# A change to a kernel

A Trainium2 kernel in raw Bass for eight cores. Each change is traced through the code before it is run; then its result is given, and at the end why.

## The inputs

From the reference program:

~~~python
kernel_name = 'mk_sandwich_d1_jaxref_r8_811da1'
~~~

The reference program's inputs, by name, type and shape, before any split over the cores:

~~~text
L0_attn_x: float32 [4, 1024, 128]
L0_attn_w_attn: float32 [384, 128]
L0_attn_b_attn: float32 [384]
L0_attn_w_proj: float32 [128, 128]
L0_attn_b_proj: float32 [128]
L0_attn_w_assign: float32 [64, 128]
L0_ffn_ln1_g: float32 [128]
L0_ffn_ln1_b: float32 [128]
L0_ffn_w_qkv: float32 [128, 384]
L0_ffn_b_qkv: float32 [384]
L0_ffn_w_o: float32 [128, 128]
L0_ffn_b_o: float32 [128]
L0_ffn_ln2_g: float32 [128]
L0_ffn_ln2_b: float32 [128]
L0_ffn_gate_w: float32 [128, 8]
L0_ffn_gate_b: float32 [8]
L0_ffn_W1: float32 [8, 128, 512]
L0_ffn_b1: float32 [8, 512]
L0_ffn_W2: float32 [8, 512, 128]
L0_ffn_b2: float32 [8, 128]
~~~

## The kernel

This version passes the check below. Parts that the changes do not touch are left out, as marked.

~~~python
import struct
from typing import Callable
from dataclasses import dataclass
import concourse.bass as bass
from concourse import mybir
from contextlib import ExitStack
P = 128
B, T, C = 4, 1024, 128
CORES = 8
OWN = B * T // CORES
H, D = 16, 8
HG, J = 4, 4
NT, NOWN = T // P, OWN // P
NCL, GS = 64, 32
NTPC = T // NCL
NCPG = GS // NTPC
NG = T // GS
E, DFF = 8, 512
FC = DFF // P
TK = T + NCL
PARTS = 3
PAIRS = [(1, 3), (1, 2), (1, 1), (2, 1), (3, 1), (2, 2)]
ROWS = len(PAIRS) * D
KROWS = ROWS + PARTS
MASKS = 64
MAX0, MAX1 = MASKS + ROWS, MASKS + KROWS
NOCT = P // NTPC
KSPAN = (NG // 2 - 1) * NCPG + GS
TABS = 8 + GS + 2 * KSPAN + NCL + NOCT
HW = 32
SCALE = float(D) ** -0.5
EPS = 1e-5
NEG = -1e30
TWO_ONES = struct.unpack("f", struct.pack("I", 0x3F803F80))[0]
fp32 = mybir.dt.float32
bf16 = mybir.dt.bfloat16
ALU = mybir.AluOpType
ACT = mybir.ActivationFunctionType
AX = mybir.AxisListType
LN_AND_EXP = 6
def over(ap, n, axis=1):
    a = ap.unsqueeze(axis)
    s = list(a.shape)
    s[axis] = n
    return a.broadcast_to(s)
class Chain:
    def __init__(self, eng, sem, n=0):
        self.eng, self.sem, self.n = eng, sem, n
    def __call__(self, ins):
        self.n += 1
        ins.then_inc(self.sem, 1)
        self.eng.wait_ge(self.sem, self.n)
class Buffers:
    pass
def program(nc, A, out):
    ctx = ExitStack()
    v = Buffers()
    with ctx:
        def sb(name, shape, dt=fp32):
            return ctx.enter_context(nc.sbuf_tensor(name, shape, dt))
        v.sem = lambda name: ctx.enter_context(nc.semaphore(name))
        dram = lambda name, shape: nc.dram_tensor(name, shape, bf16, kind="Internal").ap()
# ... lines 63 to 66 left out
        v.ps = ctx.enter_context(nc.psum_tensor("ps", [P, 8, 512], fp32))
# ... lines 68 to 71 left out
        v.hT = sb("hT", [P, T])
# ... lines 73 to 80 left out
        def carve(n):
            place[0] += n
            return work[:, place[0] - n:place[0]]
# ... lines 84 to 92 left out
        v.wp, v.wo = sb("wp", [P, C]), sb("wo", [P, C])
        v.bprow, v.borow = sb("bprow", [P, C]), sb("borow", [P, C])
# ... lines 95 to 97 left out
        v.QF2, v.QR2, v.KF2, v.KR2 = (sb(n, [P, 512]) for n in ("QF2", "QR2", "KF2", "KR2"))
        v.Qp2, v.Kp2 = (sb(n, [P, PARTS, 512], bf16) for n in ("Qp2", "Kp2"))
# ... lines 100 to 104 left out
        def table(n):
            place[0] += n
            return tabs[:, place[0] - n:place[0]]
        v.tabs = tabs
        v.cols, v.qtab, v.ktab, v.ctab, v.ind = (table(n) for n in (8, GS, 2 * KSPAN, NCL, NOCT))
        (v.BQ1, v.BK1, v.BQ2, v.BK2, v.G1, v.B1, v.G2, v.B2) = range(8)
# ... lines 111 to 125 left out
        v.Y = v.was
# ... lines 127 to 137 left out
        v.stored_q2, v.stored_k2 = v.sem("query_parts2_stored"), [v.sem(f"key_parts2_half{h}_stored") for h in range(2)]
# ... lines 139 to 145 left out
            def _(sp):
                for stage in stages:
                    stage.sync(sp)
            @block.scalar
            def _(act):
                for stage in stages:
                    stage.scalar(act)
            @block.gpsimd
            def _(pool):
                for stage in stages:
                    stage.gpsimd(pool)
            @block.vector
            def _(dve):
                for stage in stages:
                    stage.vector(dve)
            @block.tensor
            def _(pe):
                for stage in stages:
                    stage.tensor(pe)
# ... lines 165 to 171 left out
def nothing(eng):
    pass
def row_stats(dve, chain, v, src, n):
    for t in range(n):
        last = dve.bn_stats(v.stat[:, t, :], src(t))
    chain(last)
    for t in range(n):
        last = dve.bn_aggr(v.mv[:, t, :], v.stat[:, t, :])
    return last
def bank(v, i, n=2):
    return v.ps[:, i:i + n, :].rearrange("p a n -> p (a n)")
def keep_busy(pe, v, i, n):
    for _ in range(n):
        pe.matmul(v.ps[:, i, :], v.fill[:, 0:P], v.fill[:, :], start=True, stop=True)
def sliding(ap, at, n, step, width):
    a = ap[:, at:at + width]
    return bass.AP(a.tensor, a.offset, [a.ap[0], [step, n], [1, width]])
def inverse_root(act, logged, n, log, out, variance, eps, scale=1.0):
    act.activation(log, variance, ACT.Ln, bias=eps[:, 0:1], scale=scale).then_inc(logged, 1)
    act.wait_ge(logged, n)
    return act.activation(out, log, ACT.Exp, scale=-0.5)
def prepare1(A, v):
    S = {n: v.sem(f"p1_{n}") for n in (
# ... lines 195 to 199 left out
    KC = v.KF[:, T:TK]
# ... lines 201 to 217 left out
    def store(eng, n):
        for a in range(PARTS):
            eng.wait_ge(ready["q", a], n + 1)
            store_part(eng, v.q1_dram[n], 0, a, v.Qp[:, a, cols(n)]).then_inc(v.q_stored[n], 16)
            eng.wait_ge(ready["k", a], n + 1)
            store_part(eng, v.k1_dram[n], 1, a, v.Kp[:, a, cols(n)]).then_inc(v.k_stored[n], 16)
    def copy_query_masks(act, g):
        first = 0 if g else 1
        act.activation(v.Qst[0:MASKS, 0, g, first:J], over(v.Qst[0:MASKS, 0, 0, 0, :], J - first), ACT.Copy)
    def copy_key_masks(act, g):
        first = 0 if g else 1
        act.activation(v.Kst[0:MASKS, g, first:J].bitcast(fp32), over(v.Kst[0:MASKS, 0, 0, :].bitcast(fp32), J - first),
                       ACT.Copy).then_inc(v.masked0, 1)
    def scalar(act):
        v.load_tables(act)
        for n in range(2):
            act.wait_ge(S["aggr"], n + 1)
            inverse_root(act, S["log"], n + 1, v.small[:, 0, n * 4:n * 4 + 4], v.small[:, 1, n * 4:n * 4 + 4],
                         v.mv[:, n * 4:n * 4 + 4, 1], v.eps).then_inc(S["root"], 1)
            act.wait_ge(S["turned"], n + 1)
            act.activation(v.hT[:, cols(n)], v.ps[:, n, :], ACT.Copy).then_inc(S["hT"], 1)
            if n == 0:
                act.dma_start(v.Qst[0:MASKS, 1].rearrange("p g j n -> p (g j) n"), over(qm[:, cols(1)], H)).then_inc(v.masked, 16)
        act.wait_ge(v.mask_loaded, 32)
        copy_query_masks(act, 0)
        for n in range(2):
            act.wait_ge(S["qf"], n + 1)
            act.activation(v.Qp[:, 0, cols(n)], v.QF[:, cols(n)], ACT.Copy).then_inc(ready["q", 0], 1)
            act.wait_ge(S["kf"], n + 1)
            act.activation(v.Kp[:, 0, cols(n)], v.KF[:, cols(n)], ACT.Copy).then_inc(ready["k", 0], 1)
            if n == 0:
                act.wait_ge(S["shifted"], 1)
                act.activation(v.wT[:, :], v.sm[:, :], ACT.Exp).then_inc(S["ex"], 1)
                copy_key_masks(act, 0)
            else:
                act.wait_ge(S["cx_ps"], 1)
                act.activation(v.cxT[:, :].rearrange("p (a c) -> p a c", a=2), over(v.ps[:, 1, 0:NCL], 2), ACT.Copy)\
                   .then_inc(S["cx"], 1)
            act.wait_ge(S["qr"], n + 1)
            act.activation(v.Qp[:, 1, cols(n)], v.QR[:, cols(n)], ACT.Copy).then_inc(ready["q", 1], 1)
            act.wait_ge(S["kr"], n + 1)
            act.activation(v.Kp[:, 1, cols(n)], v.KR[:, cols(n)], ACT.Copy).then_inc(ready["k", 1], 1)
        for a in range(PARTS):
            act.wait_ge(v.kc_ready, a + 1)
# ... lines 262 to 270 left out
    def gpsimd(pool):
        chain = Chain(pool, S["const"])
        chain(pool.memset(v.Vst[:, :, :, D:HW], 0.0))
        chain(pool.memset(v.Vcl[:, :, :], 0.0))
        chain(pool.memset(v.Vst[:, :, :, D:D + 1], 1.0))
        chain(pool.memset(v.Vcl[0:64, :, D:D + 1], 1.0))
        chain(pool.memset(v.Vcl[64:P, :, HW + D:HW + D + 1], 1.0))
        pool.wait_ge(S["values"], 1)
    def vector(dve):
        chain = Chain(dve, S["chain"])
# ... lines 281 to 283 left out
        for n in range(2):
# ... lines 285 to 289 left out
            for t in half:
                last = dve.bn_aggr(v.mv[:, t, :], v.stat[:, t, :])
            last.then_inc(S["aggr"], 1)
            dve.wait_ge(S["root"], n + 1)
            for t in half:
                dve.tensor_scalar(v.XN[:, t, :], v.X[:, t, :], v.mv[:, t, 0:1], v.small[:, 1, t:t + 1],
                                  ALU.subtract, ALU.mult).then_inc(S["norm"], 1)
        dve.wait_ge(S["was"], 16)
        dve.wait_ge(S["norm"], NT)
        chain(dve.tensor_tensor(v.was[:, :, :], v.was[:, :, :], v.XN[:, :, :], ALU.mult))
        dve.tensor_reduce(v.lg[:, :], v.was[:, :, :], AX.X, ALU.add).then_inc(S["lg"], 1)
        def value_q(n):
            dve.wait_ge(S["q_ps"], n + 1)
            dve.scalar_tensor_tensor(grouped(v.QF[:, cols(n)]), grouped(v.ps[:, 2 + n, :]), v.cols[:, v.BQ1:v.BQ1 + 1],
                                     over(v.qtab, NG // 2), ALU.add, ALU.mult).then_inc(S["qf"], 1)
        def value_k(n):
            dve.wait_ge(S["k_ps"], n + 1)
            dve.scalar_tensor_tensor(grouped(v.KF[:, cols(n)]), grouped(v.ps[:, 4 + n, :]), v.cols[:, v.BK1:v.BK1 + 1],
                                     sliding(v.ktab, n * KSPAN, NG // 2, NCPG, GS), ALU.add, ALU.mult).then_inc(S["kf"], 1)
        def rest_q(n):
            dve.wait_ge(ready["q", 0], n + 1)
            dve.wait_ge(S["qf"], n + 1)
            dve.tensor_tensor(v.QR[:, cols(n)], v.QF[:, cols(n)], v.Qp[:, 0, cols(n)], ALU.subtract).then_inc(S["qr"], 1)
        def rest_k(n):
            dve.wait_ge(ready["k", 0], n + 1)
            dve.wait_ge(S["kf"], n + 1)
            dve.tensor_tensor(v.KR[:, cols(n)], v.KF[:, cols(n)], v.Kp[:, 0, cols(n)], ALU.subtract).then_inc(S["kr"], 1)
        def last_q(n):
            dve.wait_ge(ready["q", 1], n + 1)
            dve.wait_ge(S["qr"], n + 1)
            dve.tensor_tensor(v.Qp[:, 2, cols(n)], v.QR[:, cols(n)], v.Qp[:, 1, cols(n)], ALU.subtract)\
               .then_inc(ready["q", 2], 1)
        def last_k(n):
            dve.wait_ge(ready["k", 1], n + 1)
            dve.wait_ge(S["kr"], n + 1)
            dve.tensor_tensor(v.Kp[:, 2, cols(n)], v.KR[:, cols(n)], v.Kp[:, 1, cols(n)], ALU.subtract)\
               .then_inc(ready["k", 2], 1)
# ... lines 327 to 374 left out
    def tensor(pe):
# ... lines 376 to 378 left out
        for n in range(2):
            for t in range(n * 4, n * 4 + 4):
                pe.wait_ge(S["norm"], t + 1)
                last = pe.transpose(v.ps[:, n, t % 4 * C:t % 4 * C + C], v.XN[:, t, :], v.ident[:, :])
            last.then_inc(S["turned"], 1)
# ... lines 384 to 386 left out
            pe.wait_ge(S["w1"], 16)
            pe.wait_ge(S["hT"], n + 1)
            pe.matmul(v.ps[:, 2 + n, :], v.w1[:, 0:C], v.hT[:, cols(n)], start=True, stop=True).then_inc(S["q_ps"], 1)
            pe.matmul(v.ps[:, 4 + n, :], v.w1[:, C:2 * C], v.hT[:, cols(n)], start=True, stop=True).then_inc(S["k_ps"], 1)
        for t in range(NT):
            last = pe.matmul(v.ps[:, 6 + t // 4, t % 4 * C:t % 4 * C + C], v.hT[:, t * P:t * P + P],
# ... lines 393 to 400 left out
        last.then_inc(S["cx_ps"], 1)
        pe.wait_ge(S["kf"], 1)
        pe.wait_ge(S["cx"], 1)
        pe.matmul(v.ps[:, 4, 0:NCL], v.w1[:, C:2 * C], v.cxT[:, 0:NCL], start=True, stop=True)
        pe.matmul(v.ps[:, 4, P:2 * P], v.cxT[:, :], v.w1[:, 2 * C:3 * C], start=True, stop=True).then_inc(S["ck"], 1)
        pe.wait_ge(S["qf"], 2)
        keep_busy(pe, v, 3, 36)
    return Stage(sync, scalar, gpsimd, vector, tensor)
STACKED = slice(MASKS, MASKS + ROWS)
STACKED_MAXIMA = [slice(64 * i + ROWS, 64 * i + KROWS) for i in range(2)]
def head_rows(dram, gs):
    return dram[gs.start * J * D:gs.stop * J * D].rearrange("(j d) i n -> (d i) j n", d=D)
def load_queries(eng, v, h, gs):
    eng.dma_start(v.Qst[STACKED, h, gs].rearrange("p g j n -> p (g j) n"), head_rows(v.q1_dram[h], gs))\
        .then_inc(v.stacked1[gs.start], 16)
def load_keys(eng, v, h, gs):
    eng.dma_start(v.Kst[STACKED, gs, :, h * 512:h * 512 + 512].rearrange("p g j n -> p (g j) n"), head_rows(v.k1_dram[h], gs))\
        .then_inc(v.stacked1[gs.start], 16)
def load_clusters(eng, v):
    eng.dma_start(v.Kst[STACKED, :, :, T:TK].rearrange("p g j n -> p (g j) n"), head_rows(v.c1_dram, slice(0, HG)))\
        .then_inc(v.c_loaded, 16)
def store_part(eng, dram, side, a, src):
    at = [i for i, pair in enumerate(PAIRS) if pair[side] == a + 1]
    step = at[1] - at[0] if len(at) > 1 else 1
    return eng.dma_start(dram[:, at[0]:at[-1] + 1:step, :], over(src, len(at)))
def late_loads(A, v):
    return [(v.bvrow[:, 1, :], A["b_v2"].partition_broadcast(P)), (v.w2[:, :], A["w_qkv2"]),
            (v.wp[:, :], A["w_proj"]), (v.wo[:, :], A["w_o"]),
            (v.bprow[:, :], A["b_proj"].partition_broadcast(P)), (v.borow[:, :], A["b_o"].partition_broadcast(P)),
            (v.gw[:, :], A["gate_w"]),
            (v.gbrow[:, :], A["gate_b"].partition_broadcast(P)), (v.iota[:, :], A["c_iota"]),
            (v.b1T[:, :, :], A["b1T"]), (v.b2b[:, :, :].rearrange("p e c -> p (e c)"), A["b2"].partition_broadcast(P))]
def expert_loads(A, v):
    return [(v.W1[:, :, :], A["W1"].rearrange("e p f -> p e f")),
            (v.W2[:, :, :, :].rearrange("p e f c -> p (e f) c"), A["W2"].rearrange("e (f p) c -> p (e f) c", p=P))]
def attend1(A, v, prepare):
    S = {n: v.sem(f"a1_{n}") for n in (
        "s1_full", "s1_free", "chain", "split", "turn", "mt", "rows0", "rows1", "s2_full", "exp", "av", "osb",
        "over", "normed")}
    UNITS = 2 * HG
    QU = T // 2
    TILES = QU // P
    M = J * TILES
    PIECES = TILES
    CHUNKS = 2 + TILES
    START = PIECES + 4
    TURN_AFTER, LAST_TURN_AFTER = 2, 1
    CLUSTERS = 2
    OVER_AFTER = 1
    LAG = 3
    RING = len(v.ring)
    SLOTS = 2
    place = lambda u: (u % HG, u // HG)
    AHEAD = 3
    PREPARE_AT = {29: 0, 31: 1, 34: 2, 37: 3, 40: 4, 42: 5, 44: 6, 46: 7}
    ONE_SLOT = 28
    def order():
        steps, waiting, due = [], [], []
        pieces = 0
        def look_ahead(want, c=0):
            nonlocal pieces
            while pieces < min(want, UNITS * PIECES):
                steps.append(("piece", pieces // PIECES, pieces % PIECES))
                pieces += 1
                if pieces == PIECES:
                    steps.append(("turn", 0, 0))
                elif pieces % PIECES == TURN_AFTER and pieces > 2 * PIECES:
                    steps.append(("turn", pieces // PIECES - 1, 0))
                if pieces == UNITS * PIECES:
                    due.append((c + LAST_TURN_AFTER, "turn", UNITS - 1, 0))
        def values(n):
            for w in waiting[:n]:
                steps.append(("av", *w))
                if w[1] == CHUNKS - 1:
                    steps.append(("copy", w[0], 0))
                    due.append((w[0] * CHUNKS + w[1] + LAG + OVER_AFTER, "over", w[0], 0))
            del waiting[:n]
        look_ahead(START)
        for c in range(UNITS * CHUNKS):
            steps.append(("chunk", c // CHUNKS, c % CHUNKS))
            waiting.append((c // CHUNKS, c % CHUNKS))
            look_ahead(2 * PIECES + 2 + (c + 1) * PIECES // CHUNKS, c)
            if len(waiting) >= LAG and (waiting[0][1] or len(waiting) > LAG):
                values(1 if waiting[0][1] else CLUSTERS)
            for event in sorted(due):
                if event[0] <= c:
                    due.remove(event)
                    steps.append(event[1:])
            if c in PREPARE_AT:
                steps.append(("prepare", 0, PREPARE_AT[c]))
        values(len(waiting))
        steps.extend(event[1:] for event in sorted(due))
        return steps
    STEPS = order()
# ... lines 495 to 499 left out
    def free_slot(pe, n):
        if n >= 2:
            pe.wait_ge(S["s1_free"], n - 1 if n <= ONE_SLOT else n)
        return slot(n)
    def sync(sp):
# ... lines 505 to 537 left out
    def spare_bank(pe, turned, overs):
        for sem, n in (("mt", turned), ("normed", overs)):
            if n:
                pe.wait_ge(S[sem], n)
    def tensor(pe):
        n1 = n2 = turned = overs = 0
        preparing = prepare.tensor(pe)
        for kind, u, k in STEPS:
# ... lines 546 to 549 left out
            Q, K = v.Qst[0:MAX1, h, g], v.Kst[0:MAX1, g]
# ... lines 551 to 616 left out
    def vector(dve):
        chain = Chain(dve, S["chain"])
        n1 = 0
        preparing = prepare.vector(dve)
        for kind, u, k in STEPS:
            if kind == "prepare":
                next(preparing)
                continue
            s = u % SLOTS
            if kind == "piece":
                if k == 0 and u >= SLOTS:
                    dve.wait_ge(S["turn"], u - SLOTS + 1)
                dve.wait_ge(S["s1_full"], n1 + 1)
                banks = slot(n1)
                dve.tensor_reduce(v.Mneg[s][:, :].rearrange("p (j t) -> p j t", j=J)[:, :, k],
                                  banks[:, :, 0:2 * (P + NCL)].rearrange("p a (j n) -> p a j n", j=2),
                                  AX.X, ALU.max, negate=True).then_inc(S["s1_free"], 1)
                n1 += 1
                if k == PIECES - 1:
                    m, r = v.Mneg[s][:, 0:M], v.Mres[s][:, 0:M]
                    part = [v.Mpart[s][:, a * M:a * M + M] for a in range(PARTS)]
                    dve.wait_ge(S["s1_free"], n1)
                    chain(dve.tensor_copy(part[0], m))
                    chain(dve.tensor_tensor(r, m, part[0], ALU.subtract))
                    chain(dve.tensor_copy(part[1], r))
                    dve.tensor_tensor(part[2], r, part[1], ALU.subtract).then_inc(S["split"], 1)
            elif kind == "turn":
                if u >= SLOTS:
                    dve.wait_ge(S[f"rows{s}"], 16 * (u // SLOTS))
                dve.wait_ge(S["turn"], u + 1)
                dve.tensor_copy(v.MT[s][0:PARTS * M, :], v.ps[0:PARTS * M, 7, 0:P // 2].bitcast(bf16))\
                   .then_inc(S["mt"], 1)
            elif kind == "over":
                g, h = place(u)
                dve.wait_ge(S["over"], u + 1)
                heads = v.ps[:, 7, 0:QU].rearrange("p (t j r) -> p t j r", t=TILES, j=J)
                chain(dve.reciprocal(v.rec[:, 0:M], v.ps[:, 7, 0:QU].rearrange("p (n r) -> p n r", r=HW)[:, :, D]))
                att = v.XN[:, h * TILES:h * TILES + TILES, g * J * D:(g + 1) * J * D]
                dve.tensor_tensor(att.rearrange("p t (j d) -> p t j d", j=J), heads[:, :, :, 0:D],
                                  over(v.rec[:, 0:M].rearrange("p (t j) -> p t j", j=J), D, 3), ALU.mult)\
                   .then_inc(S["normed"], 1)
    def scalar(act):
        n = 0
        preparing = prepare.scalar(act)
        for kind, u, k in STEPS:
# ... lines 662 to 669 left out
                n += 1
            elif kind == "copy":
                act.wait_ge(S["av"], (u + 1) * CHUNKS)
                if u >= 2:
                    act.wait_ge(S["over"], u - 1)
                act.activation(v.Osb[u % 2][:, 0:QU], v.ps[:, 6, 0:QU], ACT.Copy).then_inc(S["osb"], 1)
    return Stage(sync, scalar, prepare.gpsimd, vector, tensor)
def attend2(A, v, first, prepare):
    S = {n: v.sem(f"a2_{n}") for n in (
        "slot_full", "slot_free", "chain", "chain_pool", "joined", "split", "rows0", "rows1", "s2_full", "exp", "av", "osb")}
    cuts = [(128, 128, 128, 128)] + [(256, 256)] * (HG - 2) + [(256, 128, 128)]
    spans = [(g, sum(cuts[g][:i]), cuts[g][i]) for g in range(HG) for i in range(len(cuts[g]))]
    UNITS = len(spans)
    tiles = lambda u: spans[u][2] // P
    keys = lambda u: 512 // spans[u][2]
    by_head = lambda g: max(cuts[g]) == P
    def halves_of(u):
        g, q0, nq = spans[u]
        return v.Mhalf[:, :, g, q0 // P * 4:(q0 + nq) // P * 4]
    def stack(u):
        g, q0, nq = spans[u]
        if by_head(g):
            return v.Q2[:, g].rearrange("p (j n) -> p j n", j=2)[:, :, q0:q0 + nq]
        return v.Q2[:, g, 2 * q0:2 * q0 + 2 * nq].rearrange("p (j n) -> p j n", j=2)
    loads_of = lambda g: 16 * 2 * (1 + (1 if by_head(g) else len(cuts[g])))
    steps_of = lambda u: NT // keys(u) * 2
    pieces_of = lambda u: tiles(u) * 2 * 2
    EARLY = 14
    PREPARE_AT = {0: (0, 1), 1: (2,), 2: (3,), 3: (4,), 4: (5,), 5: (6,), 7: (7,)}
    LEAD, TURN_LEAD = 6, 3
    TURN_AFTER, OVER_AFTER = 3, 1
    LAG, GROUP = 2, 2
    RING, BANKS = len(v.ring), 3
    SLOTS = 2
    def order():
        steps, waiting, due = [], [], []
        pieces = [(u, k) for u in range(UNITS) for k in range(0, pieces_of(u), 2)][:EARLY]
        pieces += [(u, k) for u in range(UNITS) for k in range(pieces_of(u)) if (u, k) not in pieces]
        ready = [pieces.index((u, pieces_of(u) - 1)) + 1 for u in range(UNITS)]
        fills = [(u, k) for u in range(UNITS) for k in range(steps_of(u))]
        done = 0
        start = [sum(steps_of(w) for w in range(u)) for u in range(UNITS)]
        want = [max(ready[u] for u in range(UNITS) if max(0, start[u] - LEAD) <= c)
                for c in range(len(fills))]
        for c in reversed(range(len(fills) - 1)):
            want[c] = max(want[c], want[c + 1] - 1 - (c < 16 and c % 2))
        def look_ahead(want):
            nonlocal done
            while done < min(want, len(pieces)):
                u, k = pieces[done]
                for part in PREPARE_AT.get(done, ()):
                    steps.append(("prepare", 0, part))
                steps.append(("piece", u, k))
                done += 1
                if k == pieces_of(u) - 1:
                    due.append((done + TURN_AFTER - (u == 0), "turn", u, 0))
                for event in sorted(due):
                    if event[0] <= done:
                        due.remove(event)
                        steps.append(event[1:])
        overs = []
        for c, (u, k) in enumerate(fills):
            look_ahead(want[c])
            for event in sorted(due):
                if start[event[2]] <= c + TURN_LEAD:
                    due.remove(event)
                    steps.append(event[1:])
            steps.append(("fill", u, k))
            waiting.append((u, k))
            if len(waiting) >= LAG + GROUP or c == len(fills) - 1:
                while len(waiting) >= (LAG + GROUP if c < len(fills) - 1 else 1):
                    for w in waiting[:GROUP]:
                        assert w[0] == waiting[0][0]
                    steps.append(("av", waiting[0][0], waiting[0][1] // GROUP))
                    last = waiting[GROUP - 1]
                    del waiting[:GROUP]
                    if last[1] == steps_of(last[0]) - 1:
                        steps.append(("copy", last[0], 0))
                        overs.append((c + OVER_AFTER, last[0]))
            for at, w in list(overs):
                if at <= c:
                    overs.remove((at, w))
                    steps.append(("over", w, 0))
        steps.extend(("over", w, 0) for at, w in overs)
        return steps
    STEPS = order()
# ... lines 756 to 759 left out
    def sync(sp):
        halves = [(i, slice(64 * i, 64 * i + ROWS)) for i in range(2)]
        def queries(g):
            for i, rows in halves:
                src = head_rows(v.q2_dram, slice(g, g + 1))[:, i::2, :]
                if by_head(g):
                    sp.dma_start(v.Q2[rows, g].rearrange("p (j n) -> p j n", j=2), src).then_inc(v.stacked2[0][g], 16)
                else:
                    for u in range(UNITS):
                        if spans[u][0] == g:
                            q0, nq = spans[u][1:]
                            sp.dma_start(stack(u)[rows, :, :], src[:, :, q0:q0 + nq]).then_inc(v.stacked2[0][g], 16)
        def keys_of(g, h):
            for i, rows in halves:
                sp.dma_start(v.K2[:, g][rows, :, h * 512:h * 512 + 512], head_rows(v.k2_dram[h], slice(g, g + 1))[:, i::2, :])\
                    .then_inc(v.stacked2[h][g], 16)
        sp.wait_ge(v.stored_q2, 16 * PARTS)
        sp.wait_ge(v.stored_k2[0], 16 * PARTS)
        for g in range(HG):
            queries(g)
            keys_of(g, 0)
        prepare.sync(sp)
        sp.wait_ge(v.stored_k2[1], 16 * PARTS)
        for g in range(HG):
            keys_of(g, 1)
        sp.wait_ge(v.attended1, v.n_attended1[1])
        sent = [0, 0]
        for u in range(UNITS):
            g, q0, nq = spans[u]
            R = PARTS * 2 * tiles(u)
# ... lines 790 to 801 left out
    def tensor(pe):
        n1 = n2 = groups = 0
        def free_slot():
            if n1 >= 2:
                pe.wait_ge(S["slot_free"], n1 - 1)
            return slot(n1)
        preparing = prepare.tensor(pe)
        for kind, u, k in STEPS:
# ... lines 810 to 813 left out
            Q, K = stack(u), v.K2[:, g]
            if kind == "piece":
                t, jp, half = k // 4, k // 2 % 2, k % 2
                if k < 2:
                    pe.wait_ge(v.stacked2[half][g], 32 if half else loads_of(g))
                    pe.wait_ge(v.rows2_set, 64)
                if n1 < 2:
# ... lines 821 to 829 left out
            elif kind == "turn":
                R = PARTS * 4 * tiles(u)
# ... lines 832 to 871 left out
    def vector(dve):
        chain = Chain(dve, S["chain"])
        n1 = 0
        preparing = prepare.vector(dve)
        for kind, u, k in STEPS:
            if kind == "prepare":
                next(preparing)
            s = u % SLOTS
            g, q0, nq = spans[u]
            if kind not in ("piece", "turn", "over"):
                continue
            banks = slot(n1)
            n1 += 1
            if kind == "piece":
                t, jp, half = k // 4, k // 2 % 2, k % 2
                dve.wait_ge(S["slot_full"], n1)
                highest = halves_of(u)[:, half].rearrange("p (i j t) -> p i j t", i=2, j=2)[:, :, jp, t]
                dve.tensor_reduce(highest, banks, AX.X, ALU.max, negate=True).then_inc(S["slot_free"], 1)
                if k == pieces_of(u) - 1:
                    M = 4 * tiles(u)
                    dve.wait_ge(S["slot_free"], n1)
                    if u >= SLOTS:
                        dve.wait_ge(S["split"], u - SLOTS + 1)
                    dve.tensor_tensor(v.Mneg[s][:, 0:M], halves_of(u)[:, 0], halves_of(u)[:, 1], ALU.min)\
                       .then_inc(S["joined"], 1)
            elif kind == "turn":
                R = PARTS * 4 * tiles(u)
                if u >= SLOTS:
                    dve.wait_ge(S[f"rows{s}"], rows_in(u - SLOTS))
                dve.wait_ge(S["slot_full"], n1)
                dve.tensor_copy(v.MT[s][0:R, :], banks[0:R, 0, 0:P // 2].bitcast(bf16)).then_inc(S["slot_free"], 1)
            elif kind == "over":
                M = J * tiles(u)
                dve.wait_ge(S["slot_full"], n1)
                o = banks[:, 0, 0:nq]
                heads = o.rearrange("p (t j r) -> p t j r", t=tiles(u), j=J)
                if u:
                    dve.wait_ge(S["slot_free"], normed[u - 1])
                chain(dve.reciprocal(v.rec[:, 0:M], o.rearrange("p (n r) -> p n r", r=HW)[:, :, D]))
                t0 = q0 // P
                att = v.XN[:, t0:t0 + tiles(u), g * J * D:(g + 1) * J * D]
                dve.tensor_tensor(att.rearrange("p t (j d) -> p t j d", j=J), heads[:, :, :, 0:D],
                                  over(v.rec[:, 0:M].rearrange("p (t j) -> p t j", j=J), D, 3), ALU.mult)\
                   .then_inc(S["slot_free"], 1)
    def gpsimd(pool):
        prepare.gpsimd(pool)
        chain = Chain(pool, S["chain_pool"])
# ... lines 919 to 930 left out
    def scalar(act):
        n = groups = 0
        preparing = prepare.scalar(act)
        for kind, u, k in STEPS:
            if kind == "prepare":
                next(preparing)
            elif kind == "fill":
                act.wait_ge(S["s2_full"], n // 2 + 1)
                for i in range(2):
                    if n >= RING:
                        act.wait_ge(S["av"], (n - RING) // 4 + 1)
                    act.activation(v.ring[n % RING][:, :], v.ps[:, 4 + n % BANKS, :], ACT.Exp, scale=SCALE)\
                       .then_inc(S["exp"], 1)
                    n += 1
            elif kind == "av":
                groups += 1
            elif kind == "copy":
                nq = spans[u][2]
                act.wait_ge(S["av"], groups)
                if u >= 2:
                    act.wait_ge(S["slot_free"], normed[u - 2])
                act.activation(v.Osb[u % 2][:, 0:nq], v.ps[:, 7, 0:nq], ACT.Copy).then_inc(S["osb"], 1)
    return Stage(sync, scalar, gpsimd, vector, tensor)
def project(pe, v, t, w):
    return pe.matmul(v.ps[:, t, 0:C], v.hT[:, t * P:t * P + P], w[:, :], start=True, stop=True)
class Prepare2:
    NAMES = ("att_turned", "att", "y_ps", "y", "chain", "aggr", "log", "root", "norm", "turned", "hT", "q_ps", "k_ps", "v_ps",
             "qf", "kf", "q1", "k1", "qr", "kr", "q2", "k2", "q3", "k3", "z", "values")
    PER_HALF = {"y": 4, "chain": 3, "aggr": 2, "log": 3, "root": 2, "norm": 4}
    def __init__(self, v, n, S):
        self.v, self.n, self.S = v, n, S
        self.done, self.n_done = S["values"], n + 1
        self.tiles = range(n * 4, n * 4 + 4)
        self.cols = slice(n * 512, n * 512 + 512)
        self.at, self.y_at, self.q_at, self.k_at, self.v_at = ((2, 3, 3, 2, 3), (4, 5, 5, 6, 7))[n]
        self.small = lambda k: v.small[:, k, n * 4:n * 4 + 4]
        self.col = lambda k: v.cols[:, k:k + 1]
    def wait(self, eng, name, n):
        eng.wait_ge(self.S[name], n + self.n * self.PER_HALF.get(name, 1))
    def tensor(self, pe):
        v, S, n, tiles = self.v, self.S, self.n, self.tiles
        tile_at = lambda b, t: v.ps[:, b, t % 4 * C:t % 4 * C + C]
        pe.wait_ge(v.late, v.n_late)
        pe.wait_ge(v.attended1, v.n_attended1[n])
        pe.wait_ge(v.pieces1, v.n_pieces1[n])
        for t in tiles:
            last = pe.transpose(tile_at(self.at, t), v.XN[:, t, :], v.ident[:, :])
        last.then_inc(S["att_turned"], 1)
        yield
        self.wait(pe, "att", 1)
        for t in tiles:
            last = pe.matmul(tile_at(self.y_at, t), v.hT[:, t * P:t * P + P], v.wp[:, :], start=True, stop=True)
        last.then_inc(S["y_ps"], 1)
        yield
        yield
        yield
        for t in tiles:
            self.wait(pe, "norm", t % 4 + 1)
            last = pe.transpose(tile_at(self.at, t), v.XN[:, t, :], v.ident[:, :])
        last.then_inc(S["turned"], 1)
        yield
        self.wait(pe, "hT", 1)
        if n == 0:
            pe.matmul(v.ps[:, self.q_at, :], v.w2[:, 0:C], v.hT[:, self.cols], start=True, stop=True).then_inc(S["q_ps"], 1)
        pe.matmul(v.ps[:, self.k_at, :], v.w2[:, C:2 * C], v.hT[:, self.cols], start=True, stop=True).then_inc(S["k_ps"], 1)
        yield
        if n == 0:
            self.wait(pe, "qf", 1)
        for t in tiles:
            last = pe.matmul(tile_at(self.v_at, t), v.hT[:, t * P:t * P + P], v.w2[:, 2 * C:3 * C], start=True, stop=True)
        last.then_inc(S["v_ps"], 1)
        yield
        yield
    def scalar(self, act):
        v, S, n = self.v, self.S, self.n
        self.wait(act, "att_turned", 1)
        act.activation(v.hT[:, self.cols], v.ps[:, self.at, :], ACT.Copy).then_inc(S["att"], 1)
        yield
        yield
        variance = v.mv[:, n * 4:n * 4 + 4, 1]
        self.wait(act, "aggr", 1)
        inverse_root(act, S["log"], 1 + 3 * n, self.small(0), self.small(1), variance, v.eps).then_inc(S["root"], 1)
        yield
        self.wait(act, "aggr", 2)
        act.activation(self.small(4), variance, ACT.Ln, bias=v.eps[:, 0:1]).then_inc(S["log"], 1)
        act.activation(self.small(5), variance, ACT.Ln, bias=v.eps2[:, 0:1], scale=1.0 + EPS).then_inc(S["log"], 1)
        self.wait(act, "log", 3)
        act.activation(v.small[:, 2:4, n * 4:n * 4 + 4], v.small[:, 4:6, n * 4:n * 4 + 4], ACT.Exp, scale=-0.5).then_inc(S["root"], 1)
        yield
        self.wait(act, "turned", 1)
        act.activation(v.hT[:, self.cols], v.ps[:, self.at, :], ACT.Identity, bias=self.col(v.B1), scale=self.col(v.G1))\
           .then_inc(S["hT"], 1)
        yield
        for a, rest, whole in ((0, v.QF2, v.KF2), (1, v.QR2, v.KR2)):
            if n == 0:
                self.wait(act, "qr" if a else "qf", 1)
                act.activation(v.Qp2[:, a, :], rest[:, :], ACT.Copy).then_inc(S[f"q{a + 1}"], 1)
            self.wait(act, "kr" if a else "kf", 1)
            if n:
                act.wait_ge(v.stored_k2[0], 16 * PARTS)
            act.activation(v.Kp2[:, a, :], whole[:, :], ACT.Copy).then_inc(S[f"k{a + 1}"], 1)
            yield
        yield
    def vector(self, dve):
        v, S, n, tiles = self.v, self.S, self.n, self.tiles
        chain = Chain(dve, S["chain"], n * self.PER_HALF["chain"])
        rstd, rz, rr = (self.small(k) for k in (1, 2, 3))
        mean = lambda t: v.mv[:, t, 0:1]
        def spreads():
            for t in tiles:
                last = dve.bn_aggr(v.mv[:, t, :], v.stat[:, t, :])
            last.then_inc(S["aggr"], 1)
        yield
        dve.wait_ge(v.late, v.n_late)
        self.wait(dve, "y_ps", 1)
        for t in tiles:
            dve.tensor_tensor(v.Y[:, t, :], v.ps[:, self.y_at, t % 4 * C:t % 4 * C + C], v.bprow[:, :], ALU.add).then_inc(S["y"], 1)
            if t % 4:
                self.wait(dve, "y", t % 4)
                dve.bn_stats(v.stat[:, t - 1, :], v.Y[:, t - 1, :])
        self.wait(dve, "y", 4)
        chain(dve.bn_stats(v.stat[:, tiles[-1], :], v.Y[:, tiles[-1], :]))
        spreads()
        yield
        self.wait(dve, "root", 1)
        for t in tiles:
            last = dve.scalar_tensor_tensor(v.X[:, t, :], v.Y[:, t, :], rstd[:, t % 4:t % 4 + 1], v.X[:, t, :], ALU.mult, ALU.add)
        chain(last)
        if n == 0:
            self.wait(dve, "aggr", 1)
            dve.tensor_tensor(v.shift1[:, 0:NOWN], v.mv[:, 0:NOWN, 0], rstd, ALU.mult).then_inc(S["z"], 1)
        for t in tiles:
            last = dve.bn_stats(v.stat[:, t, :], v.X[:, t, :])
        chain(last)
        if n == 0:
            self.wait(dve, "z", 1)
        spreads()
        yield
        self.wait(dve, "root", 2)
        for t in tiles:
            dve.tensor_scalar(v.XN[:, t, :], v.X[:, t, :], mean(t), rr[:, t % 4:t % 4 + 1], ALU.subtract, ALU.mult)\
               .then_inc(S["norm"], 1)
        yield
        if n == 0:
# ... lines 1075 to 1077 left out
        if n == 0:
            self.wait(dve, "q_ps", 1)
            dve.tensor_scalar(v.QF2[:, :], v.ps[:, self.q_at, :], self.col(v.BQ2), None, ALU.add).then_inc(S["qf"], 1)
        self.wait(dve, "k_ps", 1)
        dve.tensor_scalar(v.KF2[:, :], v.ps[:, self.k_at, :], self.col(v.BK2), None, ALU.add).then_inc(S["kf"], 1)
        yield
        if n == 0:
            self.wait(dve, "q1", 1)
            self.wait(dve, "qf", 1)
            dve.tensor_tensor(v.QR2[:, :], v.QF2[:, :], v.Qp2[:, 0, :], ALU.subtract).then_inc(S["qr"], 1)
        self.wait(dve, "k1", 1)
        self.wait(dve, "kf", 1)
        dve.tensor_tensor(v.KR2[:, :], v.KF2[:, :], v.Kp2[:, 0, :], ALU.subtract).then_inc(S["kr"], 1)
        self.wait(dve, "v_ps", 1)
        dve.tensor_tensor(v.Vst[:, tiles[0]:tiles[-1] + 1, :, 0:D], v.ps[:, self.v_at, :].rearrange("p (t h d) -> p t h d", t=4, h=H),
                          over(v.bvrow[:, 1, :].rearrange("p (h d) -> p h d", h=H), 4), ALU.add).then_inc(S["values"], 1)
        yield
        if n == 0:
            self.wait(dve, "q2", 1)
            self.wait(dve, "qr", 1)
            dve.tensor_tensor(v.Qp2[:, 2, :], v.QR2[:, :], v.Qp2[:, 1, :], ALU.subtract).then_inc(S["q3"], 1)
        self.wait(dve, "k2", 1)
        self.wait(dve, "kr", 1)
        dve.tensor_tensor(v.Kp2[:, 2, :], v.KR2[:, :], v.Kp2[:, 1, :], ALU.subtract).then_inc(S["k3"], 1)
        yield
    def gpsimd(self, pool):
        v, S = self.v, self.S
        if self.n == 0:
            self.wait(pool, "z", 1 + NOWN)
            pool.wait_ge(v.late, v.n_late)
            pool.tensor_tensor(v.Z[:, :, :], v.Z[:, :, :], over(v.borow[:, :], NOWN), ALU.add)
    def sync(self, sp):
        v, S, n = self.v, self.S, self.n
        for a in range(PARTS):
            if n == 0:
                self.wait(sp, f"q{a + 1}", 1)
                store_part(sp, v.q2_dram, 0, a, v.Qp2[:, a, :]).then_inc(v.stored_q2, 16)
            self.wait(sp, f"k{a + 1}", 1)
            store_part(sp, v.k2_dram[n], 1, a, v.Kp2[:, a, :]).then_inc(v.stored_k2[n], 16)
def route(v):
    S = {n: v.sem(f"r_{n}") for n in (
        "att_turned", "att", "y_ps", "chain", "aggr", "log", "root", "norm", "turned", "hT", "added")}
    log, rstd = v.small[:, 0, 0:NOWN], v.small[:, 1, 0:NOWN]
    col = lambda k: v.cols[:, k:k + 1]
    v.routed = S["hT"]
    def tensor(pe):
        pe.wait_ge(v.attended2, v.n_attended2)
        for t in range(NOWN):
            last = pe.transpose(v.ps[:, 4, t * C:t * C + C], v.XN[:, t, :], v.ident[:, :])
        last.then_inc(S["att_turned"], 1)
        pe.wait_ge(S["att"], 1)
        for t in range(NOWN):
            project(pe, v, t, v.wo).then_inc(S["y_ps"], 1)
        for t in range(NOWN):
            pe.wait_ge(S["norm"], t + 1)
            last = pe.transpose(v.ps[:, 5, t * C:t * C + C], v.XN[:, t, :], v.ident[:, :])
        last.then_inc(S["turned"], 1)
    def scalar(act):
        act.wait_ge(S["att_turned"], 1)
        act.activation(v.hT[:, 0:OWN], v.ps[:, 4, :], ACT.Copy).then_inc(S["att"], 1)
        act.wait_ge(S["aggr"], 1)
        inverse_root(act, S["log"], 1, log, rstd, v.mv[:, 0:NOWN, 1], v.eps).then_inc(S["root"], 1)
        act.wait_ge(S["turned"], 1)
        act.activation(v.hT[:, 0:OWN], v.ps[:, 5, :], ACT.Identity, bias=col(v.B2), scale=col(v.G2))\
           .then_inc(S["hT"], 1)
    def vector(dve):
        chain = Chain(dve, S["chain"])
        for t in range(NOWN):
            dve.wait_ge(S["y_ps"], t + 1)
            dve.tensor_tensor(v.Z[:, t, :], v.Z[:, t, :], v.ps[:, t, 0:C], ALU.add).then_inc(S["added"], 1)
            if t >= 1:
                dve.wait_ge(S["added"], t)
                dve.bn_stats(v.stat[:, t - 1, :], v.Z[:, t - 1, :])
        dve.wait_ge(S["added"], NOWN)
        chain(dve.bn_stats(v.stat[:, NOWN - 1, :], v.Z[:, NOWN - 1, :]))
        for t in range(NOWN):
            last = dve.bn_aggr(v.mv[:, t, :], v.stat[:, t, :])
        last.then_inc(S["aggr"], 1)
        dve.wait_ge(S["root"], 1)
        for t in range(NOWN):
            dve.tensor_scalar(v.XN[:, t, :], v.Z[:, t, :], v.mv[:, t, 0:1], rstd[:, t:t + 1],
                              ALU.subtract, ALU.mult).then_inc(S["norm"], 1)
    return Stage(nothing, scalar, nothing, vector, tensor)
def experts(v, out):
    S = {n: v.sem(f"e_{n}") for n in (
        "lg_ps", "chain", "delta", "ex", "hid_ps", "relu", "out_ps", "out_tile", "added", "tile", "aggr", "log", "root", "fin",
        "stored")}
    log, rstd = v.small[:, 0, 0:NOWN], v.small[:, 1, 0:NOWN]
    def out_bank(e, t):
        return 4 + e % 2 if e < E - 1 else (5, 6, 7, 4)[t]
# ... lines 1168 to 1170 left out
        def hidden(e):
            for f in range(FC):
                if e:
                    pe.wait_ge(S["relu"], (e - 1) * FC + f + 1)
                pe.matmul(v.ps[:, f, :], v.W1[:, e, f * P:f * P + P], v.hT[:, 0:OWN], start=True, stop=True)\
                  .then_inc(S["hid_ps"], 1)
# ... lines 1177 to 1198 left out
    def scalar(act):
# ... lines 1200 to 1209 left out
        for t in range(NOWN):
            act.wait_ge(S["aggr"], t + 1)
            inverse_root(act, S["log"], t + 1, log[:, t:t + 1], rstd[:, t:t + 1], v.mv[:, t, 1:2], v.eps).then_inc(S["root"], 1)
    def vector(dve):
        chain = Chain(dve, S["chain"])
        def finish(t):
            dve.wait_ge(S["root"], t + 1)
            chain(dve.tensor_scalar(v.Z[:, t, :], v.Z[:, t, :], v.mv[:, t, 0:1], rstd[:, t:t + 1],
                                    ALU.subtract, ALU.mult))
            dve.scalar_tensor_tensor(v.Z[:, t, :], v.X[:, t, :], v.shift1[:, t:t + 1], v.Z[:, t, :],
                                     ALU.subtract, ALU.add).then_inc(S["fin"], 1)
        L, hit1, first1, L2, hit2, first2 = (v.GL[:, k, :, :] for k in range(6))
        m1, m2, i1, delta, ex, den, i2 = (v.red[:, k, :] for k in range(7))
        iota = over(v.iota[:, :], NOWN)
        dve.wait_ge(S["lg_ps"], 1)
        chain(dve.tensor_tensor(L, v.ps[:, 6, 0:NOWN * E].rearrange("p (t e) -> p t e", t=NOWN),
                                over(v.gbrow[:, :], NOWN), ALU.add))
        chain(dve.tensor_reduce(m1, L, AX.X, ALU.max))
        chain(dve.tensor_tensor(hit1, L, over(m1, E, 2), ALU.is_equal))
        chain(dve.scalar_tensor_tensor(first1, hit1, -float(E), iota, ALU.mult, ALU.add))
        chain(dve.tensor_reduce(i1, first1, AX.X, ALU.min))
        chain(dve.tensor_tensor(hit1, first1, over(i1, E, 2), ALU.is_equal))
        chain(dve.scalar_tensor_tensor(L2, hit1, -3.0e38, L, ALU.mult, ALU.add))
        chain(dve.tensor_reduce(m2, L2, AX.X, ALU.max))
        dve.tensor_tensor(delta, m2, m1, ALU.subtract).then_inc(S["delta"], 1)
        chain(dve.tensor_tensor(hit2, L2, over(m2, E, 2), ALU.is_equal))
        chain(dve.scalar_tensor_tensor(first2, hit2, -float(E), iota, ALU.mult, ALU.add))
        chain(dve.tensor_reduce(i2, first2, AX.X, ALU.min))
        chain(dve.tensor_tensor(hit2, first2, over(i2, E, 2), ALU.is_equal))
        dve.wait_ge(S["ex"], 1)
        chain(dve.tensor_scalar(den, ex, 1.0, None, ALU.add))
        chain(dve.reciprocal(m1, den))
        chain(dve.tensor_tensor(first2, hit2, over(ex, E, 2), ALU.mult))
        chain(dve.tensor_tensor(first1, first2, hit1, ALU.add))
        chain(dve.tensor_tensor(v.EW[:, :, :], first1, over(m1, E, 2), ALU.mult))
        def add_b2(e):
            for t in range(NOWN):
                last = dve.scalar_tensor_tensor(v.Z[:, t, :], v.b2b[:, e, :], v.EW[:, t, e:e + 1], v.Z[:, t, :],
                                                ALU.mult, ALU.add)
            chain(last)
        add_b2(0)
        for e in range(E):
            if e + 1 < E:
                add_b2(e + 1)
            for t in range(NOWN):
                if e == E - 1 and t < NOWN - 1:
                    dve.wait_ge(S["out_tile"], t + 1)
                else:
                    dve.wait_ge(S["out_ps"], e + 1)
                last = dve.scalar_tensor_tensor(v.Z[:, t, :], v.ps[:, out_bank(e, t), t * C:t * C + C],
                                                v.EW[:, t, e:e + 1], v.Z[:, t, :], ALU.mult, ALU.add)
                if e == E - 1:
                    last.then_inc(S["tile"], 1)
                    dve.wait_ge(S["tile"], t + 1)
                    chain(dve.bn_stats(v.stat[:, t, :], v.Z[:, t, :]))
                    dve.bn_aggr(v.mv[:, t, :], v.stat[:, t, :]).then_inc(S["aggr"], 1)
                    if t >= 1:
                        finish(t - 1)
            if e < E - 1:
                last.then_inc(S["added"], 1)
                dve.wait_ge(S["added"], e + 1)
        finish(NOWN - 1)
    def sync(sp):
        for t in range(NOWN):
            sp.wait_ge(S["fin"], t + 1)
            sp.dma_start(out[t * P:t * P + P, :], v.Z[:, t, :]).then_inc(S["stored"], 16)
        sp.wait_ge(S["stored"], 16 * NOWN)
    return Stage(sync, scalar, nothing, vector, tensor)
def constants(half):
# ... lines 1279 to 1281 left out
    def table(pos):
        ang = np.asarray(pos, f)[:, None] * div
        s = np.stack([np.sin(ang), np.cos(ang)], axis=-1).reshape(len(pos), D).astype(f)
        a = np.stack([s[:, :D // 2], s[:, D // 2:]], axis=-1).reshape(len(pos), D)
        return np.ascontiguousarray(np.tile(a, (1, H)).T)
# ... lines 1287 to 1296 left out
    return {
# ... lines 1298 to 1301 left out
        "c_iota": np.tile(np.arange(E, dtype=f), (P, 1)),
# ... lines 1303 to 1307 left out
def kernel(**inputs):
# ... lines 1309 to 1324 left out
    for core in range(CORES):
# ... lines 1326 to 1333 left out
    A = {n[3:]: nc.dram_tensor(n, x.shape, mybir.dt.from_np(x.dtype), kind="ExternalInput").ap()
         for n, x in maps[0].items()}
    out = nc.dram_tensor("out_dram", (OWN, C), fp32, kind="ExternalOutput").ap()
# ... lines 1337 to 1340 left out
~~~

## The check

Each version is built for the chip and then run in the instruction-level simulator with its race detector on. The run must end, and the outputs must be finite and agree with the reference within bounds. A version can fail by a data race, a semaphore race, a deadlock, NaN or inf, wrong values, a read of memory that it has not written, or a refusal by the build. The simulator fills memory that was never written with NaN and refuses most reads of bytes that still belong to an earlier tile.

## Change 1, to the kernel above

~~~diff
--- before.py
+++ after.py
@@ -452,7 +452,7 @@
     SLOTS = 2
     place = lambda u: (u % HG, u // HG)
     AHEAD = 3
-    PREPARE_AT = {29: 0, 31: 1, 34: 2, 37: 3, 40: 4, 42: 5, 44: 6, 46: 7}
+    PREPARE_AT = {29: 0, 33: 1, 35: 2, 38: 3, 40: 4, 42: 5, 44: 6, 46: 7}
     ONE_SLOT = 28
     def order():
         steps, waiting, due = [], [], []
@@ -694,8 +694,8 @@
     loads_of = lambda g: 16 * 2 * (1 + (1 if by_head(g) else len(cuts[g])))
     steps_of = lambda u: NT // keys(u) * 2
     pieces_of = lambda u: tiles(u) * 2 * 2
-    EARLY = 14
-    PREPARE_AT = {0: (0, 1), 1: (2,), 2: (3,), 3: (4,), 4: (5,), 5: (6,), 7: (7,)}
+    EARLY = 10
+    PREPARE_AT = {0: (0, 1), 1: (2,), 2: (3,), 3: (4,), 4: (5,), 5: (6,), 6: (7,)}
     LEAD, TURN_LEAD = 6, 3
     TURN_AFTER, OVER_AFTER = 3, 1
     LAG, GROUP = 2, 2
@@ -956,13 +956,13 @@
 class Prepare2:
     NAMES = ("att_turned", "att", "y_ps", "y", "chain", "aggr", "log", "root", "norm", "turned", "hT", "q_ps", "k_ps", "v_ps",
              "qf", "kf", "q1", "k1", "qr", "kr", "q2", "k2", "q3", "k3", "z", "values")
-    PER_HALF = {"y": 4, "chain": 3, "aggr": 2, "log": 3, "root": 2, "norm": 4}
+    PER_HALF = {"y": 4, "y_ps": 4, "chain": 3, "aggr": 2, "log": 3, "root": 2, "norm": 4}
     def __init__(self, v, n, S):
         self.v, self.n, self.S = v, n, S
         self.done, self.n_done = S["values"], n + 1
         self.tiles = range(n * 4, n * 4 + 4)
         self.cols = slice(n * 512, n * 512 + 512)
-        self.at, self.y_at, self.q_at, self.k_at, self.v_at = ((2, 3, 3, 2, 3), (4, 5, 5, 6, 7))[n]
+        self.at, self.y_at, self.q_at, self.k_at, self.v_at = ((2, (3, 3, 3, 3), 3, 2, 3), (4, (5, 6, 7, 4), 5, 6, 7))[n]
         self.small = lambda k: v.small[:, k, n * 4:n * 4 + 4]
         self.col = lambda k: v.cols[:, k:k + 1]
     def wait(self, eng, name, n):
@@ -979,8 +979,7 @@
         yield
         self.wait(pe, "att", 1)
         for t in tiles:
-            last = pe.matmul(tile_at(self.y_at, t), v.hT[:, t * P:t * P + P], v.wp[:, :], start=True, stop=True)
-        last.then_inc(S["y_ps"], 1)
+            pe.matmul(tile_at(self.y_at[t % 4], t), v.hT[:, t * P:t * P + P], v.wp[:, :], start=True, stop=True).then_inc(S["y_ps"], 1)
         yield
         yield
         yield
@@ -996,6 +995,7 @@
         yield
         if n == 0:
             self.wait(pe, "qf", 1)
+            self.wait(pe, "q1", 1)
         for t in tiles:
             last = pe.matmul(tile_at(self.v_at, t), v.hT[:, t * P:t * P + P], v.w2[:, 2 * C:3 * C], start=True, stop=True)
         last.then_inc(S["v_ps"], 1)
@@ -1021,15 +1021,20 @@
         act.activation(v.hT[:, self.cols], v.ps[:, self.at, :], ACT.Identity, bias=self.col(v.B1), scale=self.col(v.G1))\
            .then_inc(S["hT"], 1)
         yield
-        for a, rest, whole in ((0, v.QF2, v.KF2), (1, v.QR2, v.KR2)):
-            if n == 0:
-                self.wait(act, "qr" if a else "qf", 1)
-                act.activation(v.Qp2[:, a, :], rest[:, :], ACT.Copy).then_inc(S[f"q{a + 1}"], 1)
-            self.wait(act, "kr" if a else "kf", 1)
-            if n:
-                act.wait_ge(v.stored_k2[0], 16 * PARTS)
-            act.activation(v.Kp2[:, a, :], whole[:, :], ACT.Copy).then_inc(S[f"k{a + 1}"], 1)
-            yield
+        if n == 0:
+            self.wait(act, "q_ps", 1)
+            act.activation(v.Qp2[:, 0, :], v.ps[:, self.q_at, :], ACT.Identity, bias=self.col(v.BQ2)).then_inc(S["q1"], 1)
+        self.wait(act, "k_ps", 1)
+        if n:
+            act.wait_ge(v.stored_k2[0], 16 * PARTS)
+        act.activation(v.Kp2[:, 0, :], v.ps[:, self.k_at, :], ACT.Identity, bias=self.col(v.BK2)).then_inc(S["k1"], 1)
+        yield
+        if n == 0:
+            self.wait(act, "qr", 1)
+            act.activation(v.Qp2[:, 1, :], v.QR2[:, :], ACT.Copy).then_inc(S["q2"], 1)
+        self.wait(act, "kr", 1)
+        act.activation(v.Kp2[:, 1, :], v.KR2[:, :], ACT.Copy).then_inc(S["k2"], 1)
+        yield
         yield
     def vector(self, dve):
         v, S, n, tiles = self.v, self.S, self.n, self.tiles
@@ -1042,9 +1047,9 @@
             last.then_inc(S["aggr"], 1)
         yield
         dve.wait_ge(v.late, v.n_late)
-        self.wait(dve, "y_ps", 1)
         for t in tiles:
-            dve.tensor_tensor(v.Y[:, t, :], v.ps[:, self.y_at, t % 4 * C:t % 4 * C + C], v.bprow[:, :], ALU.add).then_inc(S["y"], 1)
+            self.wait(dve, "y_ps", t % 4 + 1 if n else 4)
+            dve.tensor_tensor(v.Y[:, t, :], v.ps[:, self.y_at[t % 4], t % 4 * C:t % 4 * C + C], v.bprow[:, :], ALU.add).then_inc(S["y"], 1)
             if t % 4:
                 self.wait(dve, "y", t % 4)
                 dve.bn_stats(v.stat[:, t - 1, :], v.Y[:, t - 1, :])
~~~

### Trace

1. The hunks in order.
 - attend1 `PREPARE_AT`: parts 1, 2, 3 move from chunks 31, 34, 37 to 33, 35, 38.
 - attend2: `EARLY` goes 14 to 10, and part 7 moves from piece 7 to piece 6.
 - `PER_HALF` gains `"y_ps": 4`, and `y_at` becomes a tuple: (3,3,3,3) for n=0 and (5,6,7,4) for n=1.
 - PE `tensor` part 1: one `y_ps` increment per matmul, bank per tile.
 - PE part 6, n=0: added wait on `q1`.
 - ACT parts 5 and 6: `Qp2[:,0]` and `Kp2[:,0]` now come from PSUM through Identity with a bias, not from `QF2`/`KF2`.
 - DVE part 1: wait per tile for n=1, wait for 4 for n=0.

2. Attend1 placement. CHUNKS=6, PIECES=4, so look-ahead at c=29 wants 10 + 30*4//6 = 30 pieces, and at c=32 it wants 32, which is all of them. `over` for unit 3 is due at 18+5+3+1 = 27, before part 0 at 29. Keys 29,33,35,38,40,42,44,46 are increasing and below 48. PE part 1 at 33 waits `att`, which ACT emits at part 0. Every generator still meets parts 0 to 7 in order.

3. ACT yields. Old: part 0, an empty part 1, parts 2, 3, 4, two from the loop, and one more, which makes 8. New: the loop is replaced by two blocks, each ending in `yield`, plus the last. The count is again 8, so no `next` runs out. Lines 1075 to 1077 of DVE are left out, but the diff does not alter its yields.

4. Attend2 with EARLY=10. Units 0 to 3 have 4 pieces and unit 4 has 8. The first ten pieces are (0,0),(0,2),(1,0),(1,2),(2,0),(2,2),(3,0),(3,2),(4,0),(4,2). The eleventh is (0,1), the first with half=1, which needs `k2_dram[1]`. Could it be reached before the preparation that produces those keys? Part 7 is emitted at done=6, before the piece numbered 6, so all parts precede piece 10 on PE and DVE. `ready[0]`=12 and `ready[1]`=14; unit 1 starts at fill 4, and 4-6 is below 0, so `want[0]` is at least 14. All parts therefore precede the first fill too, and ACT has them before its first Exp.
 For unit 4 the rest runs 1,3,4,5,6,7, with k=7 last, so the join still follows all its pieces. PE waits for stacking at k=0 and k=1, each the first of its half. No cycle appears.

5. `y_ps` counts. n=0: PE makes 1 to 4, and DVE waits 4+0 = 4 for every tile, which keeps bank 3 free of PE writes during DVE reads. n=1: `self.wait(dve, "y_ps", t % 4 + 1 ...)` gives 5,6,7,8, and PE increments to 5,6,7,8 at its four matmuls. A DVE read of bank 5 can overlap a PE write of bank 6, but these are different banks. The increments come from one engine, whose matmuls complete in order by the Trainium skill's TensorE page.

6. New early users of banks 4, 6, 7 for n=1. Bank 4 holds the first transposes (`at`=4); ACT reads it and increments `att`, for which PE waits before tile 7 writes bank 4. Later norm transposes into bank 4 wait for all `norm`, which follows the Y reads by data. Attend1 leaves bank 6 with the ACT copy and bank 7 with DVE `over`; PE waits `attended1 >= n_attended1[1]` at part 0. Those definitions are partly left out, but the last `over` depends on the last copy, and attention must be complete before its output is transposed. The slot helper and fill lines of attend2 are left out; the printed ring uses banks 4 to 6, and its fills come after part 7 in `STEPS`. Bank 6 is reused by K at part 5 and bank 7 by V at part 6, behind `hT`, which lies behind all the Y reads.

7. Operands of the new ACT instructions. The input is fp32 PSUM `[128,512]`, one bank; the output is bf16 SBUF; bias is a `[P,1]` column from `v.cols`. Identity with column bias is already used for `hT`, so no new function is introduced. A per-partition bias matches DVE's `ALU.add` of the same columns. Is the split still right if the two engines round differently? `QR2 = QF2 - Qp2[:,0]` takes the actual rounded part, so any difference falls into the residual. Values stay right.

8. Ordering of the split. DVE `qr` waits `q1` and `qf`; `kr` waits `k1` and `kf`. ACT `q2` waits `qr`, and `k2` waits `kr`. For n=1 the `stored_k2[0]` wait (48) precedes the write of `Kp2[:,0]`, and the later `Kp2[:,1]` write is on the same ACT stream behind it. `Kp2[:,2]` is behind `k2`. `KF2` is now read by DVE alone, so its overwrite for n=1 follows on that engine, after the n=0 part 7 wait on `kr`. `KR2` is overwritten after DVE waited `k2` of n=0.

9. PSUM release. Bank 3, n=0: PE writes V after `qf` and the added `q1`, so both readers are done. Bank 2 (K, n=0) and bank 6 (K, n=1): DVE waits `k1` before `values`, the `done` semaphore, so a consumer of `done` is also behind ACT's read.

10. Do ACT and DVE meet in one bank? After `q_ps`, ACT reads bank 3 for `Qp2` and DVE reads bank 3 for `QF2`; nothing orders the two reads. The same holds for K in bank 2 and bank 6. The Trainium skill's PSUM page says that ScalarE and VectorE reads of one bank and quadrant at the same time raise `PSUM_COLLISION` on the chip and can return wrong data. This is a genuine hardware hazard and stays open. In the sense of memory ordering the pair is read against read with no writer between them, so either order returns the same bytes; a detector of conflicting accesses reports it only if it also models bank collisions between readers. The skill does not say what the simulator does with such a pair.

11. Deadlock with the added `q1` wait. PE part 6 is at chunk 44; ACT part 5 is at 42 and needs `q_ps` from PE part 5 at 42. The chain PE, ACT, PE moves forward only.

12. Weighing. Counts, yields, schedules, values and bank releases close. The riskiest new access is ACT's read of `v.ps[:, self.q_at, :]`: its writer is closed by the `q_ps` wait and its overwriter by `self.wait(pe, "q1", 1)`. What remains is the unordered read beside DVE, harmless to data in a simulator that orders only conflicting accesses, but a bank conflict if readers count. The forecast is a pass, with the data race category as the main alternative.

Verdict before the run: it passes the check (chance of passing: 69 in 100).

### Result

The version failed with a data race.

~~~text
PsumBankConflict: PSUM bank conflict (core 0): Activation READ(ps) and the earlier DVE READ(ps) both use PSUM bank 3, partitions 0-31, and nothing orders them: the earlier instruction is DVE instruction #175 and engine Activation is only synchronized with DVE instructions through #168.
Prior Instruction I-1388 : DVE TensorScalarPtr wait:S[p2_q_ps]>=1 out=[dt.float32@QF2_set:[[512, 128], [1, 512]]] in=[dt.float32@ps_set+1536:[[4096, 128], [1, 512]], dt.float32@tabs_set+2:[[236, 128], [1, 1]]] op0=AluOpType.add reverse0=False op1=AluOpType.bypass reverse1=False apply_transpose=False is_tensor_scalar_addr=False is_scalar_tensor_tensor=False is_tensor_tensor_scan=False negate_second_output=False  update:S[p2_qf]++1
Current Instruction I-455 : ACT Activation wait:S[p2_q_ps]>=1 out=[dt.bfloat16@Qp2_set:[[1536, 128], [1, 512]]] in=[dt.float32@ps_set+1536:[[4096, 128], [1, 512]], dt.float32@tabs_set+2:[[236, 128], [1, 1]], 1, 0] func=ActivationFunctionType.Identity  update:S[p2_q1]++1
~~~

## Trying a fix

Step 10 found this: on bank 3, ACT's Identity read into `Qp2` and DVE's read into `QF2` both wait only for `p2_q_ps>=1`, and ACT has seen DVE only through #168, not #175. The K reads in banks 2 and 6 repeat it. ACT must wait for `qf` and `kf`.

~~~diff
--- before.py
+++ after.py
@@ -1023,7 +1023,7 @@
         yield
         if n == 0:
-            self.wait(act, "q_ps", 1)
+            self.wait(act, "qf", 1)
             act.activation(v.Qp2[:, 0, :], v.ps[:, self.q_at, :], ACT.Identity, bias=self.col(v.BQ2)).then_inc(S["q1"], 1)
-        self.wait(act, "k_ps", 1)
+        self.wait(act, "kf", 1)
         if n:
             act.wait_ge(v.stored_k2[0], 16 * PARTS)
~~~

DVE raises `qf` and `kf` on its own PSUM reads, which already waited for the matmuls, so ACT follows both DVE and PE. DVE part 5 waits for nothing that ACT part 5 produces, so no cycle forms, and no count changes. PE still waits for `q1` before V enters bank 3. The remaining risk is a second fault in the new banks 6 and 7 or in the reuse of banks 2 and 6 by left-out lines; both look ordered. Chance of passing: 87 in 100.

The patched version passed the check.

The run confirms that the reported conflict is gone and that no other reached the check; the patched version was not run on a chip. The patch cures the fault: ACT reads each bank only after DVE's read of it. It gives up the overlap of those two reads but keeps the Identity reads from PSUM. No run tested either changed line alone. The message names only the Q pair in bank 3; that the `kf` line is needed follows from the code, where both K reads waited for `k_ps` and neither for the other. The forecast's view of the left-out lines was a guess.

## Why change 1 failed

The deciding rule is in the Trainium skill's PSUM page: two engines on one bank and quadrant at once collide, reads against reads included. Before the change, ACT waited for `qf` or `kf` and copied from `QF2` or `KF2` in SBUF, so those copies neither read these banks nor ran ahead of DVE's reads of them. On a chip, overlapping reads would end with error status 1004 and mostly wrong data.

The trace in hindsight. Step 10 found the exact pair and cited the collision rule, yet left it open, arguing that "either order returns the same bytes". That is memory-ordering reasoning, whereas the rule concerns simultaneous access to a bank. `self.wait(act, "q_ps", 1)` beside DVE's `self.wait(dve, "q_ps", 1)` showed the lack of order before the run. Step 12 then weighed a certain lack of order as a mere alternative.

Step 9 is right that PE's release is covered, but it guards only against the next writer, not between the two readers. The patched version keeps that `q1` wait, since ACT still reads bank 3.

Step 6 is loose in saying that the norm transposes into bank 4 wait for all `norm`: each waits only for its own tile's count, but the first of these counts already lies behind all the Y reads on DVE, so its conclusion stands. Step 8 is incomplete: the old waits on `qf` and `kf` had kept ACT behind DVE, and that lost order was not listed.

To carry over. When a change moves an engine's operand from an SBUF copy to the PSUM bank that another engine also reads, check that semaphore waits, direct or through a chain, order the two readers. On trn2 any two of TensorE, ScalarE and VectorE can collide when they access one bank and quadrant at the same time, whether they read or write; different banks or different quadrants do not collide.
